# Attention start-up: constant fills of the key stack and padded value buffer moved into the pipelined steps under their own semaphores, and two setup loads moved to another issuing engine

A Trainium2 kernel in raw Bass, reviewed for correctness before it was run.

## The reference

~~~python
import numpy as np
import jax
import jax.numpy as jnp
def _softmax(x, axis=-1):
    return jax.nn.softmax(x, axis=axis)
def _gelu(x):
    return jax.nn.gelu(x, approximate=True)
def _silu(x):
    return jax.nn.silu(x)
def _sigmoid(x):
    return jax.nn.sigmoid(x)
def _layernorm(x, axis=-1, eps=1e-05):
    m = jnp.mean(x, axis=axis, keepdims=True)
    v = jnp.var(x, axis=axis, keepdims=True)
    return (x - m) / jnp.sqrt(v + eps)
def _scatter_add(tgt, idx, src, axis=0):
    return tgt.at[idx].add(src)
def _segment_sum(src, seg, n):
    return jax.ops.segment_sum(src, seg, n)
kernel_name = 'mk_seq_preln_d2_jaxref_r8_16e28b'
def setup_inputs(seed: int=0):
    np.random.seed(seed)
    _w = jnp.asarray
    def _L0_attn_setup():
        import jax, jax.numpy as jnp
        import numpy as np
        NUM_HEAD = 16
        HIDDEN = 128
        HEAD_DIM = HIDDEN // NUM_HEAD
        key = jax.random.key(seed)
        k1, k2, k3, k4, k5 = jax.random.split(key, 5)
        scale = 0.02
        x = jax.random.normal(k1, (2, 256, HIDDEN), dtype=jnp.float32)
        w_in = jax.random.normal(k2, (3 * HIDDEN, HIDDEN), dtype=jnp.float32) * scale
        b_in = jax.random.normal(k3, (3 * HIDDEN,), dtype=jnp.float32) * scale
        w_out = jax.random.normal(k4, (HIDDEN, HIDDEN), dtype=jnp.float32) * scale
        b_out = jax.random.normal(k5, (HIDDEN,), dtype=jnp.float32) * scale
        return {'x': x, 'w_in': w_in, 'b_in': b_in, 'w_out': w_out, 'b_out': b_out}
    _L0_attn_in = _L0_attn_setup()
    def _L0_ffn_setup():
        import jax, jax.numpy as jnp
        import numpy as np
        E = 8
        D = 128
        DO = 128
        R = 64
        H = 32
        B, T = (8, 256)
        key = jax.random.key(seed)
        ks = jax.random.split(key, 12)
        s = lambda k, shape, fan: jax.random.normal(k, shape, jnp.float32) / np.sqrt(fan)
        return {'x': jax.random.normal(ks[0], (B, T, D), jnp.float32), 'W_base': s(ks[1], (D, DO), D), 'b_base': jnp.zeros((DO,), jnp.float32), 'Wd1': s(ks[2], (E, D, H), D), 'bd1': jnp.zeros((E, H), jnp.float32), 'Wd2': s(ks[3], (E, H, D), H), 'bd2': jnp.zeros((E, D), jnp.float32), 'Wa_down': s(ks[4], (E, D, R), D), 'ba_down': jnp.zeros((E, R), jnp.float32), 'Wa_up': s(ks[5], (E, R, DO), R), 'ba_up': jnp.zeros((E, DO), jnp.float32)}
    _L0_ffn_in = _L0_ffn_setup()
    def _L1_attn_setup():
        import jax, jax.numpy as jnp
        import numpy as np
        N_EMBD = 128
        N_HEAD = 16
        HEAD_DIM = N_EMBD // N_HEAD
        def _rope_tables(T, dim):
            inv_freq = 1.0 / 10000.0 ** (jnp.arange(0, dim, 2, dtype=jnp.float32) / dim)
            t = jnp.arange(T, dtype=jnp.float32)
            freqs = jnp.einsum('i,j->ij', t, inv_freq)
            emb = jnp.concatenate([freqs, freqs], axis=-1)
            return (jnp.cos(emb), jnp.sin(emb))
        def _apply_rope(x, cos, sin):
            x1, x2 = jnp.split(x, 2, axis=-1)
            rotated = jnp.concatenate([-x2, x1], axis=-1)
            return x * cos + rotated * sin
        key = jax.random.key(seed)
        k1, k2, k3 = jax.random.split(key, 3)
        B, T = (4, 256)
        scale = 1.0 / np.sqrt(N_EMBD)
        x = jax.random.normal(k1, (B, T, N_EMBD), dtype=jnp.float32)
        W_attn = jax.random.normal(k2, (N_EMBD, 3 * N_EMBD), dtype=jnp.float32) * scale
        W_proj = jax.random.normal(k3, (N_EMBD, N_EMBD), dtype=jnp.float32) * scale
        return {'x': x, 'W_attn': W_attn, 'W_proj': W_proj}
    _L1_attn_in = _L1_attn_setup()
    def _L1_ffn_setup():
        import jax, jax.numpy as jnp
        import numpy as np
        DIM = 128
        def _reference_tuple_inner(x, W_r, W_k, W_v, mu_r, mu_k):
            B, T, C = x.shape
            x_prev = jnp.concatenate([jnp.zeros((B, 1, C), x.dtype), x[:, :-1, :]], axis=1)
            xr = mu_r * x + (1.0 - mu_r) * x_prev
            xk = mu_k * x + (1.0 - mu_k) * x_prev
            r = jax.nn.sigmoid(jnp.einsum('btc,dc->btd', xr, W_r))
            k = jnp.einsum('btc,dc->btd', xk, W_k)
            k_act = jnp.square(jax.nn.relu(k))
            out = r * jnp.einsum('btc,dc->btd', k_act, W_v)
            new_state = x[:, -1, :]
            return (out, new_state)
        key = jax.random.key(seed)
        ks = jax.random.split(key, 6)
        B, T, C = (8, 256, DIM)
        x = jax.random.normal(ks[0], (B, T, C), dtype=jnp.float32)
        s = 1.0 / np.sqrt(C)
        W_r = jax.random.uniform(ks[1], (C, C), jnp.float32, -s, s)
        W_k = jax.random.uniform(ks[2], (C, C), jnp.float32, -s, s)
        W_v = jax.random.uniform(ks[3], (C, C), jnp.float32, -s, s)
        mu_r = jax.random.uniform(ks[4], (C,), jnp.float32)
        mu_k = jax.random.uniform(ks[5], (C,), jnp.float32)
        return {'x': x, 'W_r': W_r, 'W_k': W_k, 'W_v': W_v, 'mu_r': mu_r, 'mu_k': mu_k}
    _L1_ffn_in = _L1_ffn_setup()
    _d = {'L0_attn_x': _L0_attn_in['x'], 'L0_attn_w_in': _L0_attn_in['w_in'], 'L0_attn_b_in': _L0_attn_in['b_in'], 'L0_attn_w_out': _L0_attn_in['w_out'], 'L0_attn_b_out': _L0_attn_in['b_out'], 'L0_ffn_W_base': _L0_ffn_in['W_base'], 'L0_ffn_b_base': _L0_ffn_in['b_base'], 'L0_ffn_Wd1': _L0_ffn_in['Wd1'], 'L0_ffn_bd1': _L0_ffn_in['bd1'], 'L0_ffn_Wd2': _L0_ffn_in['Wd2'], 'L0_ffn_bd2': _L0_ffn_in['bd2'], 'L0_ffn_Wa_down': _L0_ffn_in['Wa_down'], 'L0_ffn_ba_down': _L0_ffn_in['ba_down'], 'L0_ffn_Wa_up': _L0_ffn_in['Wa_up'], 'L0_ffn_ba_up': _L0_ffn_in['ba_up'], 'L1_attn_W_attn': _L1_attn_in['W_attn'], 'L1_attn_W_proj': _L1_attn_in['W_proj'], 'L1_ffn_W_r': _L1_ffn_in['W_r'], 'L1_ffn_W_k': _L1_ffn_in['W_k'], 'L1_ffn_W_v': _L1_ffn_in['W_v'], 'L1_ffn_mu_r': _L1_ffn_in['mu_r'], 'L1_ffn_mu_k': _L1_ffn_in['mu_k']}
    _x0 = _d['L0_attn_x']
    _d['L0_attn_x'] = jax.random.normal(jax.random.fold_in(jax.random.key(seed), 1), (32, 256, 128), dtype=_x0.dtype)
    del _x0
    return _d
def reference(L0_attn_x, L0_attn_w_in, L0_attn_b_in, L0_attn_w_out, L0_attn_b_out, L0_ffn_W_base, L0_ffn_b_base, L0_ffn_Wd1, L0_ffn_bd1, L0_ffn_Wd2, L0_ffn_bd2, L0_ffn_Wa_down, L0_ffn_ba_down, L0_ffn_Wa_up, L0_ffn_ba_up, L1_attn_W_attn, L1_attn_W_proj, L1_ffn_W_r, L1_ffn_W_k, L1_ffn_W_v, L1_ffn_mu_r, L1_ffn_mu_k):
    def _L0_attn_ref(x, w_in, b_in, w_out, b_out):
        import jax, jax.numpy as jnp
        import numpy as np
        NUM_HEAD = 16
        HIDDEN = 128
        HEAD_DIM = HIDDEN // NUM_HEAD
        B, S, D = x.shape
        qkv = x @ w_in.T + b_in
        q, k, v = jnp.split(qkv, 3, axis=-1)
        def heads(t):
            return t.reshape(B, S, NUM_HEAD, HEAD_DIM).transpose(0, 2, 1, 3)
        q, k, v = (heads(q), heads(k), heads(v))
        scores = jnp.einsum('bhqd,bhkd->bhqk', q, k) / jnp.sqrt(jnp.asarray(HEAD_DIM, dtype=x.dtype))
        attn = jax.nn.softmax(scores, axis=-1)
        out = jnp.einsum('bhqk,bhkd->bhqd', attn, v)
        out = out.transpose(0, 2, 1, 3).reshape(B, S, D)
        return out @ w_out.T + b_out
    def _L0_ffn_ref(x, W_base, b_base, Wd1, bd1, Wd2, bd2, Wa_down, ba_down, Wa_up, ba_up):
        import jax, jax.numpy as jnp
        import numpy as np
        E = 8
        D = 128
        DO = 128
        R = 64
        H = 32
        B, T = (8, 256)
        base = jnp.einsum('btd,do->bto', x, W_base) + b_base
        h = jax.nn.relu(jnp.einsum('btd,edh->ebth', x, Wd1) + bd1[:, None, None, :])
        recon = jnp.einsum('ebth,ehd->ebtd', h, Wd2) + bd2[:, None, None, :]
        losses = jnp.mean((recon - x[None]) ** 2, axis=(2, 3))
        idx = jnp.argmin(losses, axis=0)
        a = jax.nn.relu(jnp.einsum('btd,bdr->btr', x, Wa_down[idx]) + ba_down[idx][:, None, :])
        adapter_out = jnp.einsum('btr,bro->bto', a, Wa_up[idx]) + ba_up[idx][:, None, :]
        return base + adapter_out
    def _L1_attn_ref(x, W_attn, W_proj):
        import jax, jax.numpy as jnp
        import numpy as np
        N_EMBD = 128
        N_HEAD = 16
        HEAD_DIM = N_EMBD // N_HEAD
        def _rope_tables(T, dim):
            inv_freq = 1.0 / 10000.0 ** (jnp.arange(0, dim, 2, dtype=jnp.float32) / dim)
            t = jnp.arange(T, dtype=jnp.float32)
            freqs = jnp.einsum('i,j->ij', t, inv_freq)
            emb = jnp.concatenate([freqs, freqs], axis=-1)
            return (jnp.cos(emb), jnp.sin(emb))
        def _apply_rope(x, cos, sin):
            x1, x2 = jnp.split(x, 2, axis=-1)
            rotated = jnp.concatenate([-x2, x1], axis=-1)
            return x * cos + rotated * sin
        B, T, C = x.shape
        H, D = (N_HEAD, HEAD_DIM)
        qkv = x @ W_attn
        q, k, v = jnp.split(qkv, 3, axis=-1)
        q = q.reshape(B, T, H, D).transpose(0, 2, 1, 3)
        k = k.reshape(B, T, H, D).transpose(0, 2, 1, 3)
        v = v.reshape(B, T, H, D).transpose(0, 2, 1, 3)
        cos, sin = _rope_tables(T, D)
        q = _apply_rope(q, cos, sin)
        k = _apply_rope(k, cos, sin)
        att = jnp.einsum('bhqd,bhkd->bhqk', q, k) * (1.0 / np.sqrt(D))
        causal = jnp.tril(jnp.ones((T, T), dtype=bool))
        att = jnp.where(causal, att, -jnp.inf)
        att = jax.nn.softmax(att, axis=-1)
        y = jnp.einsum('bhqk,bhkd->bhqd', att, v)
        y = y.transpose(0, 2, 1, 3).reshape(B, T, C)
        return y @ W_proj
    def _L1_ffn_ref(x, W_r, W_k, W_v, mu_r, mu_k):
        import jax, jax.numpy as jnp
        import numpy as np
        DIM = 128
        def _reference_tuple_inner(x, W_r, W_k, W_v, mu_r, mu_k):
            B, T, C = x.shape
            x_prev = jnp.concatenate([jnp.zeros((B, 1, C), x.dtype), x[:, :-1, :]], axis=1)
            xr = mu_r * x + (1.0 - mu_r) * x_prev
            xk = mu_k * x + (1.0 - mu_k) * x_prev
            r = jax.nn.sigmoid(jnp.einsum('btc,dc->btd', xr, W_r))
            k = jnp.einsum('btc,dc->btd', xk, W_k)
            k_act = jnp.square(jax.nn.relu(k))
            out = r * jnp.einsum('btc,dc->btd', k_act, W_v)
            new_state = x[:, -1, :]
            return (out, new_state)
        return _reference_tuple_inner(x, W_r, W_k, W_v, mu_r, mu_k)[0]
    x = L0_attn_x
    x = x + _L0_attn_ref(_layernorm(x, axis=-1), L0_attn_w_in, L0_attn_b_in, L0_attn_w_out, L0_attn_b_out)
    x = x + _L0_ffn_ref(_layernorm(x, axis=-1), L0_ffn_W_base, L0_ffn_b_base, L0_ffn_Wd1, L0_ffn_bd1, L0_ffn_Wd2, L0_ffn_bd2, L0_ffn_Wa_down, L0_ffn_ba_down, L0_ffn_Wa_up, L0_ffn_ba_up)
    x = x + _L1_attn_ref(_layernorm(x, axis=-1), L1_attn_W_attn, L1_attn_W_proj)
    x = x + _L1_ffn_ref(_layernorm(x, axis=-1), L1_ffn_W_r, L1_ffn_W_k, L1_ffn_W_v, L1_ffn_mu_r, L1_ffn_mu_k)
    return x
_drawn_inputs = setup_inputs
def setup_inputs(seed=0):
    import zlib
    import numpy as np
    out = dict(_drawn_inputs(seed))
    spreads = {'L0_ffn_b_base': (0.0, 0.1),
     'L0_ffn_bd1': (0.0, 0.1),
     'L0_ffn_bd2': (0.0, 0.1),
     'L0_ffn_ba_down': (0.0, 0.1),
     'L0_ffn_ba_up': (0.0, 0.1)}
    factors = {'L1_ffn_W_r': 4.267, 'L1_ffn_mu_r': 8.0}
    for name, (base, spread) in spreads.items():
        noise = np.random.default_rng([zlib.crc32(name.encode()), seed]).standard_normal(out[name].shape)
        drawn = base * np.exp(spread * noise) if base else spread * noise
        out[name] = jnp.asarray(drawn.astype(out[name].dtype))
    for name, factor in factors.items():
        out[name] = (out[name] * factor).astype(out[name].dtype)
    return out
~~~

## The kernel before

This version passed the check below.

Parts that the change does not touch are left out, as marked.

~~~python
import numpy as np
import concourse.bass as bass
from concourse import mybir
from contextlib import ExitStack
F32, BF16, U32 = mybir.dt.float32, mybir.dt.bfloat16, mybir.dt.uint32
ALU, ACT, AX = mybir.AluOpType, mybir.ActivationFunctionType, mybir.AxisListType
NB, T, D = 32, 256, 128
P = 128
NT = T // P
H, HD = 16, 8
NPART = 3
KROWS = NPART * NPART * HD
MROWS = NPART
NBUF = 3
X_FIRST = 4
EPS = 1e-5
class Seq:
    def __init__(self, const, turn=None, per_turn=0):
        self.const, self.turn, self.per_turn = const, turn, per_turn
    def __add__(self, k):
        return Seq(self.const + k, self.turn, self.per_turn)
    def __sub__(self, k):
# ... lines 23 to 34 left out
def upto_in_buffer(b, nbuf, per):
    turns = b.const // nbuf
    return (turns + 1) * per if b.turn is None else b.turn * per + (turns + 1) * per
def run_steps(eng, step, first, last, behind=2, ahead=3, nbuf=NBUF):
    n = (NB - ahead - behind) // nbuf * nbuf
    for s in range(first, behind):
# ... lines 41 to 46 left out
def attention(nc, name, x_sb, loading, w, causal):
    NBUF = 4
# ... lines 49 to 62 left out
    NA, NBC, NG = len(a_chunks), len(b_chunks), len(group_last)
    NP = 6 if causal else 8
    assert NBC % NP == 0 and NA % 2 == 0 and NBC % 2 == 0
    group_of = [next(g for g in range(NG) if group_last[g] >= c) for c in range(NBC)]
    LATE, PV_LATE = 4, 3
    NPOS = NBC + LATE
# ... lines 69 to 72 left out
    RECIP_T, NORMALISE = (9, 9) if causal else (10, 11)
    if causal:
        PROJECT_Q, PROJECT_K, ROPE, ROPE_SUM, PROJECT_V, VALUE = 2, 3, (3, 4), 12, 6, 8
        MOVE_QK, ROUND1, REST1, ROUND2, REST2 = 4, 13, 14, 0, 2
        STATS, RSTD, SPLIT_MAX, OUT_PROJECT, UPDATE, CENTRE = 10, 11, 12, 13, 13, 13
    else:
        PROJECT_Q, PROJECT_K, ROPE, ROPE_SUM, PROJECT_V, VALUE = 3, 3, (4, 4), 5, 5, 6
        MOVE_QK, ROUND1, REST1, ROUND2, REST2 = 3, 12, 13, 0, 1
        STATS, RSTD, SPLIT_MAX, OUT_PROJECT, UPDATE, CENTRE = 13, 15, 16, 17, 18, 17
    OUT_0 = at[NG // 2 - 1] + 1
    scratch = nc.dram_tensor(f"{name}_scratch", (NBUF, 3 * NPART - 1, P, T), BF16).ap()
    ctx = ExitStack()
    with ctx:
        def sb(nm, shape, dt=F32):
            return ctx.enter_context(nc.sbuf_tensor(f"{name}_{nm}", shape, dt))
        def sem(nm):
            return ctx.enter_context(nc.semaphore(f"{name}_{nm}"))
# ... lines 90 to 99 left out
        qstack = sb("qstack", [P, NBUF, H * T], BF16)
        kstack = sb("kstack", [P, NBUF, H * T], BF16)
        vpad = sb("vpad", [P, NBUF, NT, H * 32])
        negmax = sb("negmax", [P, NBUF, NT, H])
        mresid = sb("mresid", [P, NT, H])
# ... lines 105 to 111 left out
        def bank(nm):
            return ctx.enter_context(nc.psum_tensor(f"{name}_{nm}", [P, 512], F32))
# ... lines 114 to 118 left out
        stats_done, meanvar_done, vareps_done, rstd_done, xn_done = map(
            sem, ("stats_done", "meanvar_done", "vareps_done", "rstd_done", "xn_done"))
        xnT_in_m0, xnT_ready = sem("xnT_in_m0"), sem("xnT_ready")
        q_in_m1, k_in_m0, qk_moved, qk_ready = sem("q_in_m1"), sem("k_in_m0"), sem("qk_moved"), sem("qk_ready")
        v_in_psum, v_ready = sem("v_in_psum"), sem("v_ready")
        part_rounded, part_taken, parts_ready, stacks_loaded = map(
            sem, ("part_rounded", "part_taken", "parts_ready", "stacks_loaded"))
        a_scored, a_maxed = sem("a_scored"), sem("a_maxed")
        msplit_step, mparts_ready, maxT_in_m0, maxT_ready, maxrow_loaded = map(
            sem, ("msplit_step", "mparts_ready", "maxT_in_m0", "maxT_ready", "maxrow_loaded"))
        b_scored, exp_done, probs_ready = sem("b_scored"), sem("exp_done"), sem("probs_ready")
        if not causal:
            probs_ready = exp_done
        pv_done, out_moved = sem("pv_done"), sem("out_moved")
        recip_spread = sem("recip_spread")
        den_in_o1, recip_done, recip_in_o1, normed = map(sem, ("den_in_o1", "recip_done", "recip_in_o1", "normed"))
        y_in_psum, x_updated, consts_set = sem("y_in_psum"), sem("x_updated"), sem("consts_set")
        def stack_rows(n, which):
            ap = scratch[n, which * NPART, :, :]
            return bass.AP(ap.tensor, ap.offset,
                           [[which * P * T, NPART], [H * T, NPART * HD], [1, H * T]])
        def strided_pairs(pairs):
            ap = pairs[:, :, 0:HD]
            dims = [list(x) for x in ap.ap]
            return bass.AP(ap.tensor, ap.offset, [dims[0], dims[1], [48, 2], dims[2]])
        parts_stored = sem("parts_stored")
        NSTACK = 2
        apart = sem("apart")
        block = ctx.enter_context(nc.Block())
        @block.sync
        def _(sp):
            def step(s, r):
                b, n = s + 2, (r + 2) % NBUF
                if live(b):
                    sp.wait_ge(parts_ready, upto(b))
                    sp.sem_inc(apart, 1)
                    if begun(b - NBUF):
                        sp.wait_ge(b_scored, upto(b - NBUF, NBC))
                        sp.sem_inc(apart, 1)
                    for slot, first, count in ((0, 0, 2 * NPART), (2 * NPART, NPART, NPART - 1)):
                        sp.dma_start(scratch[n, slot:slot + count, :, :].rearrange("a p t -> p a t"),
                                     parts[:, n % 2, first:first + count, :]).then_inc(parts_stored, 16)
                    sp.wait_ge(parts_stored, b.times(32, 32))
                    sp.sem_inc(apart, 1)
                    if begun(b - 1):
                        sp.wait_ge(stacks_loaded, upto(b - 1, 16 * NSTACK))
                        sp.sem_inc(apart, 1)
                    sp.dma_start(qstack[0:KROWS, n, :], stack_rows(n, 0)).then_inc(stacks_loaded, 16)
                    sp.dma_start(kstack[0:KROWS, n, :], stack_rows(n, 1)).then_inc(stacks_loaded, 16)
                b, n = s + 1, (r + 1) % NBUF
                if live(b):
                    sp.wait_ge(maxT_ready, upto(b))
                    sp.sem_inc(apart, 1)
                    dst = qstack[KROWS:KROWS + MROWS, n, :].rearrange("p (h t) -> p h t", h=H)
                    sp.dma_start(dst, maxT[:, n, :]).then_inc(maxrow_loaded, 16)
            sp.wait_ge(consts_set, 4)
            run_steps(sp, step, -3, NB - 2, ahead=4, nbuf=NBUF)
            if loading is not None:
                sp.wait_ge(loading["late"], 16)
        @block.gpsimd
        def _(pool):
            nc.gpsimd.memset(kstack[64:P, :, :], 1.0).then_inc(consts_set, 1)
            pool.wait_ge(consts_set, 1)
            nc.gpsimd.memset(vpad[:, :, :, :], 0.0).then_inc(consts_set, 1)
            pool.wait_ge(consts_set, 2)
            pairs = vpad[:, :, :, :].rearrange("p n t (g u) -> p (n t) g u", u=64)
            nc.gpsimd.memset(pairs[:, :, :, 8:16], 1.0).then_inc(consts_set, 1)
            nc.gpsimd.memset(pairs[:, :, :, 56:64], 1.0).then_inc(consts_set, 1)
            def mask(b, c):
                region, ab, kt, groups, q0 = b_chunks[c]
                pool.wait_ge(exp_done, upto(b, NBC, c + 1))
                pool.sem_inc(apart, 1)
                n = len(groups)
                tile = probs[:, c % NP, :].rearrange("p (g q) -> p g q", g=n)[:, :, 0:P]
                nc.gpsimd.affine_select(out=tile, in_=tile, compare_op=ALU.is_ge, fill=0.0, base=0,
                                        pattern=[[0, n], [1, P]], channel_multiplier=-1)\
                    .then_inc(probs_ready, 1)
            def rest1(s, r):
                b, n = s + 3, (r + 3) % NBUF
                if live(b):
                    if begun(b - 1):
                        pool.wait_ge(parts_ready, upto(b - 1))
                    pool.wait_ge(part_rounded, upto(b, 2, 1))
                    nc.gpsimd.tensor_tensor(resid[:, :, :], qk[:, n % 2, :, :], parts[:, n % 2, 0::NPART, :],
                                            ALU.subtract).then_inc(part_taken, 1)
            def rest2(s, r):
                b, n = s + 2, (r + 2) % NBUF
                if live(b):
                    pool.wait_ge(part_rounded, upto(b, 2))
                    nc.gpsimd.tensor_tensor(parts[:, n % 2, 2::NPART, :], resid[:, :, :],
                                            parts[:, n % 2, 1::NPART, :], ALU.subtract).then_inc(parts_ready, 1)
            def inverse_spread(s, r):
                b, n = s + 4, r
                if live(b):
                    pool.wait_ge(meanvar_done, upto(b, NT))
                    pool.sem_inc(apart, 1)
                    nc.gpsimd.tensor_scalar(vareps[:, n, :], meanvar[:, n, :, 1], EPS, None, ALU.add).then_inc(vareps_done, 1)
                    pool.wait_ge(vareps_done, b.times(1, 1))
                    pool.sem_inc(apart, 1)
                    nc.gpsimd.tensor_tensor(rstd[:, n, :], vareps[:, n, :], w["neghalf"][:, 0:NT], ALU.pow)\
                        .then_inc(rstd_done, 1)
            def split_max(s, r):
# ... lines 221 to 223 left out
                pool.wait_ge(a_maxed, upto(b, NA))
                pool.sem_inc(apart, 1)
                m = [mparts[:, n, :, i, :] for i in range(NPART)]
                src = negmax[:, n, :, :]
                nc.gpsimd.tensor_copy(m[0], src).then_inc(msplit_step, 1)
                pool.wait_ge(msplit_step, b.times(3, 1))
                pool.sem_inc(apart, 1)
                nc.gpsimd.tensor_tensor(mresid[:, :, :], src, m[0], ALU.subtract).then_inc(msplit_step, 1)
                pool.wait_ge(msplit_step, b.times(3, 2))
                pool.sem_inc(apart, 1)
                nc.gpsimd.tensor_copy(m[1], mresid[:, :, :]).then_inc(msplit_step, 1)
                pool.wait_ge(msplit_step, b.times(3, 3))
                pool.sem_inc(apart, 1)
                nc.gpsimd.tensor_tensor(m[2], mresid[:, :, :], m[1], ALU.subtract).then_inc(mparts_ready, 1)
            def step(s, r):
                for p in range(NPOS):
                    if p == SPREAD and not causal and live(s - 1):
                        pool.wait_ge(recip_done, upto(s - 1))
                        if begun(s - 2):
# ... lines 243 to 245 left out
                        ones = bass.AP(one.tensor, one.offset, [list(one.ap[0]), [0, NT * H], [0, 16]])
                        nc.gpsimd.tensor_tensor(recip16[:, :, :].rearrange("p a (h c) -> p (a h) c", c=16), each16,
                                                ones, ALU.mult).then_inc(recip_spread, 1)
                    if p == SPLIT_MAX:
                        split_max(s, r)
                    if causal and p >= LATE and live(s):
                        mask(s, p - LATE)
                    if p == REST1 and not causal:
                        rest1(s, r)
                    if p == REST2 and not causal:
                        rest2(s, r)
                    if p == RSTD:
                        inverse_spread(s, r)
            run_steps(pool, step, -4, NB, ahead=4, nbuf=NBUF)
        @block.scalar
        def _(act):
            def move_out(b, n, region):
                if live(b):
                    act.wait_ge(pv_done, upto(b, NG, (region + 1) * NG // 2))
                    nc.scalar.activation(outT[:, n % 2, region * T:(region + 1) * T], bank_o[region][:, 0:T],
                                         ACT.Copy).then_inc(out_moved, 1)
            def exponential(s, r, c):
                if live(s):
                    act.wait_ge(b_scored, upto(s, NBC, c + 1))
                    if c >= NP:
                        act.wait_ge(pv_done, upto(s, NG, group_of[c - NP] + 1))
# ... lines 272 to 276 left out
            def step(s, r):
                b, n = s + 3, (r + 3) % NBUF
                for p in range(NPOS):
                    if p == TRANSPOSE_X and live(b):
                        act.wait_ge(xnT_in_m0, upto(b))
                        nc.scalar.activation(xnT[:, n % 2, :], m0[:, 0:T], ACT.Copy).then_inc(xnT_ready, 1)
                    if p == NPOS - 1 and live(s + 1):
                        act.wait_ge(maxT_in_m0, upto(s + 1))
                        nc.scalar.activation(maxT[:, (r + 1) % NBUF, :], maxT_ps, ACT.Copy).then_inc(maxT_ready, 1)
                    if p == OUT_1:
                        move_out(s - 1, (r - 1) % NBUF, 1)
                    if p >= LATE:
                        exponential(s, r, p - LATE)
                    if p == MOVE_QK and live(b) and not causal:
                        act.wait_ge(q_in_m1, upto(b))
                        nc.scalar.activation(qk[:, n % 2, 0, :], m1[:, 0:T], ACT.Identity,
                                             bias=w["bq_scaled"][:, :], scale=float(HD) ** -0.5).then_inc(qk_ready, 1)
                        nc.scalar.activation(qk[:, n % 2, 1, :], m1[:, T:2 * T], ACT.Identity, bias=w["bk"][:, :])\
                            .then_inc(qk_ready, 1)
                    if p == VALUE and live(b) and causal:
                        act.wait_ge(v_in_psum, upto(b))
                        for t in range(NT):
                            dst = strided_pairs(vpad[:, n, t, :].rearrange("p (g u) -> p g u", u=64))
                            src = m0[:, t * P:(t + 1) * P].rearrange("p (g a d) -> p g a d", a=2, d=HD)
                            nc.scalar.activation(dst, src, ACT.Copy).then_inc(v_ready, 1)
                    if p == ROUND1 and live(b):
                        act.wait_ge(qk_ready, upto(b, 2))
                        if begun(b - 2):
                            act.wait_ge(parts_stored, upto(b - 2, 32))
                        nc.scalar.activation(parts[:, n % 2, 0::NPART, :], qk[:, n % 2, :, :], ACT.Copy)\
                            .then_inc(part_rounded, 1)
                    if p == ROUND2 and live(s + 2):
                        act.wait_ge(part_taken, upto(s + 2))
                        nc.scalar.activation(parts[:, (r + 2) % 2, 1::NPART, :], resid[:, :, :], ACT.Copy)\
                            .then_inc(part_rounded, 1)
                    if p == SPREAD and causal and live(s - 1):
                        act.wait_ge(recip_done, upto(s - 1))
                        if begun(s - 2):
# ... lines 315 to 323 left out
        def _(dve):
# ... lines 325 to 332 left out
            def spread(s, r):
                b, n = s + 4, r
                if live(b):
                    if loading is not None and b.turn is None and b.const == X_FIRST:
                        dve.wait_ge(loading["x_rest"], 16)
                    for t in range(NT):
                        nc.vector.bn_stats(stats[:, n, t, :], x_sb[:, bass.ds(b.times(T, t * P), P)])\
                            .then_inc(stats_done, 1)
                    dve.wait_ge(stats_done, upto(b, NT))
                    dve.sem_inc(apart, 1)
                    for t in range(NT):
                        nc.vector.bn_aggr(meanvar[:, n, t, :], stats[:, n, t, :]).then_inc(meanvar_done, 1)
# ... lines 345 to 354 left out
            def rope(s, r, i):
                b = s + 3
                if live(b) and causal:
                    dve.wait_ge((q_in_m1, k_in_m0)[i], upto(b))
                    if begun(b - 1):
# ... lines 360 to 362 left out
            def rope_sum(s, r):
                b, n = s + 3, (r + 3) % NBUF
                if live(b) and causal:
                    dve.wait_ge(qk_moved, upto(b, 2))
                    nc.vector.tensor_tensor(qk[:, n % 2, :, :], roped[:, :, 0, :], roped[:, :, 1, :], ALU.add)\
# ... lines 368 to 373 left out
                    dve.wait_ge(part_rounded, upto(b, 2, 1))
                    nc.vector.tensor_tensor(resid[:, :, :], qk[:, n % 2, :, :], parts[:, n % 2, 0::NPART, :],
                                            ALU.subtract).then_inc(part_taken, 1)
            def rest2(s, r):
                b, n = s + 2, (r + 2) % NBUF
                if live(b):
                    dve.wait_ge(part_rounded, upto(b, 2))
                    nc.vector.tensor_tensor(parts[:, n % 2, 2::NPART, :], resid[:, :, :],
                                            parts[:, n % 2, 1::NPART, :], ALU.subtract).then_inc(parts_ready, 1)
            def value(s, r):
                b, n = s + 3, (r + 3) % NBUF
                if live(b) and not causal:
                    dve.wait_ge(v_in_psum, upto(b))
                    for t in range(NT):
                        dst = strided_pairs(vpad[:, n, t, :].rearrange("p (g u) -> p g u", u=64))
                        src = m0[:, t * P:(t + 1) * P].rearrange("p (g a d) -> p g a d", a=2, d=HD)
                        bias = w["bv"][:, :].rearrange("p (g a d) -> p g a d", a=2, d=HD)
                        nc.vector.tensor_tensor(dst, src, bias, ALU.add).then_inc(v_ready, 1)
            def invert(s, r):
                b, n = s - 1, (r - 1) % NBUF
                if live(b):
                    dve.wait_ge(den_in_o1, upto(b))
                    nc.vector.reciprocal(recip[:, n % 2, :], bank_o[1][:, 0:NT * H]).then_inc(recip_done, 1)
            def normalise(s, r):
                b, n = s - 1, (r - 1) % NBUF
# ... lines 399 to 401 left out
            def update(s, r):
                b = s - 1
                if live(b):
                    dve.wait_ge(y_in_psum, upto(b))
                    tile = x_sb[:, bass.ds(b.times(T), T)]
                    nc.vector.tensor_tensor(tile, m1[:, 0:T], tile, ALU.add).then_inc(x_updated, 1)
            def step(s, r):
                for p in range(NPOS):
                    for i in range(2):
                        if causal and p == ROPE[i]:
                            rope(s, r, i)
                    if p == INVERT:
# ... lines 414 to 420 left out
                    if p == ROPE_SUM:
                        rope_sum(s, r)
                    if p == UPDATE:
                        update(s, r)
                    if p == REST1 and causal:
                        rest1(s, r)
                    if p == REST2 and causal:
                        rest2(s, r)
                    if p == STATS:
                        spread(s, r)
                    if p == CENTRE:
                        centre(s, r)
            dve.wait_ge(consts_set, 4)
            if loading is not None:
                dve.wait_ge(loading["x_first"], 16)
            run_steps(dve, step, -4, NB, ahead=4, nbuf=NBUF)
        @block.tensor
        def _(pe):
            def score_a(b, n, c):
                if not live(b):
                    return
                if c == 0:
                    pe.wait_ge(stacks_loaded, upto(b, 16 * NSTACK))
                qt, heads, keys = a_chunks[c]
                if c >= 2:
# ... lines 446 to 454 left out
                for i, h in enumerate(heads):
                    last = nc.tensor.matmul(
                        ps[:, i * keys:(i + 1) * keys],
                        qstack[0:KROWS, n, h * T + qt * P:h * T + qt * P + P],
                        kstack[0:KROWS, n, h * T:h * T + keys],
                        start=not causal, stop=True, skip_group_check=causal)
                last.then_inc(a_scored, 1)
            def score_b(b, n, c):
# ... lines 463 to 473 left out
                for i, j in enumerate(groups):
                    h = region * 8 + j * 2 + ab
                    last = nc.tensor.matmul(
                        bank_b[c % 2][:, i * nq:(i + 1) * nq],
                        kstack[0:KROWS + MROWS, n, h * T + kt * P:h * T + kt * P + P],
                        qstack[0:KROWS + MROWS, n, h * T + q0:(h + 1) * T], start=True, stop=True)
                last.then_inc(b_scored, 1)
            def weigh(b, n, g):
# ... lines 482 to 486 left out
                if g % (NG // 2) == 0:
                    if begun(b - 1):
                        pe.wait_ge(out_moved, upto(b - 1, 2, region + 1))
                    if region == 1 and begun(b - 1):
                        pe.wait_ge(normed, upto(b - 1))
                pe.wait_ge(probs_ready, upto(b, NBC, group_last[g] + 1))
                nq = T - q0
                for j in range(4):
                    h = region * 8 + j * 2 + ab
                    c = next(c for c in range(NBC) if b_chunks[c][:3] == (region, ab, kt) and j in b_chunks[c][3])
                    i = j - b_chunks[c][3][0]
                    last = nc.tensor.matmul(
# ... lines 499 to 514 left out
            def project_q(s, r):
                b, n = s + 3, (r + 3) % NBUF
                if live(b):
                    pe.wait_ge(xnT_ready, upto(b))
                    if begun(s - 2):
                        pe.wait_ge(x_updated, upto(s - 2))
                    nc.tensor.matmul(m1[:, 0:T], w["wq"][:, :], xnT[:, n % 2, :], start=True, stop=True)
                    nc.tensor.matmul(m1[:, T:2 * T], w["wqrot" if causal else "wk"][:, :], xnT[:, n % 2, :],
# ... lines 523 to 558 left out
            def project_out(s, r):
                b, n = s - 1, (r - 1) % NBUF
                if live(b):
                    pe.wait_ge(normed, upto(b))
                    pe.wait_ge(qk_moved if causal else qk_ready, upto(s + 3, 2))
                    for t in range(NT):
                        for region in range(2):
                            last = nc.tensor.matmul(
                                m1[:, t * P:(t + 1) * P],
                                outTn[:, n % 2, region * T + t * P:region * T + (t + 1) * P],
                                w["wo"][:, region, :], start=(region == 0), stop=(region == 1))
                    last.then_inc(y_in_psum, 1)
            def transpose_max(s, r):
                b, n = s + 1, (r + 1) % NBUF
                if live(b):
                    pe.wait_ge(v_ready, upto(s + 3, NT))
                    pe.wait_ge(mparts_ready, upto(b))
                    pe.sem_inc(apart, 1)
                    for t in range(NT):
                        last = nc.tensor.transpose(
# ... lines 579 to 595 left out
                    if p == OUT_PROJECT:
                        project_out(s, r)
                    if p == NPOS - 1:
                        transpose_max(s, r)
                    if p < NA:
                        score_a(s + 1, (r + 1) % NBUF, p)
                    if p >= LATE:
                        score_b(s, r, p - LATE)
                    for g in pv_before[p]:
                        weigh(s - 1, (r - 1) % NBUF, g)
                    for g in pv_now[p]:
                        weigh(s, r, g)
            pe.wait_ge(consts_set, 4)
            run_steps(pe, step, -3, NB, ahead=4, nbuf=NBUF)
def expert_ffn(nc, x_sb, w, wa_down, ba_down, wa_up, ba_up):
    NBF = 6
    E, HE, R = 8, 32, 64
    XC, OC, H1C, HXW = P, 2 * P, 2 * P + 1, 3 * P + 1
    MC = 2 * P + 1
    ctx = ExitStack()
    with ctx:
        def sb(nm, shape, dt=F32):
            return ctx.enter_context(nc.sbuf_tensor(f"f0_{nm}", shape, dt))
        def sem(nm):
            return ctx.enter_context(nc.semaphore(f"f0_{nm}"))
# ... lines 621 to 637 left out
        def bank(nm):
            return ctx.enter_context(nc.psum_tensor(f"f0_{nm}", [P, 512], F32))
        ps_x, ps_h, ps_g, ps_l, ps_d, ps_y = (bank("x"), bank("h"), [bank("g0"), bank("g1")], bank("l"),
                                             bank("d"), bank("y"))
        stats_done, meanvar_done, vareps_done, rstd_done, xn_done = map(
            sem, ("stats_done", "meanvar_done", "vareps_done", "rstd_done", "xn_done"))
        xnT_in_psum, xnT_ready, h_in_psum, h_biased, h_ready = map(
            sem, ("xnT_in_psum", "xnT_ready", "h_in_psum", "h_biased", "h_ready"))
        moments_in_psum, moments_weighed, loss_in_psum, loss_moved, best_found, expert_known = map(
            sem, ("moments_in_psum", "moments_weighed", "loss_in_psum", "loss_moved", "best_found",
                  "expert_known"))
        down_in_psum, hid_ready, y_in_psum, x_updated, consts_set = map(
            sem, ("down_in_psum", "hid_ready", "y_in_psum", "x_updated", "consts_set"))
        adapter_loaded = [sem(f"adapter_loaded{n}") for n in range(NBF)]
        base_loaded, apart = sem("base_loaded"), sem("apart")
        NCONST = 2
        block = ctx.enter_context(nc.Block())
        def steps(eng, step, first, last):
            run_steps(eng, step, first, last, behind=6, ahead=3, nbuf=NBF)
        @block.sync
        def _(sp):
# ... lines 659 to 661 left out
            def step(s, n):
                if not live(s):
                    return
                sp.wait_ge(expert_known, upto(s))
                sp.sem_inc(apart, 1)
                if begun(s - NBF):
                    sp.wait_ge(y_in_psum, upto(s - NBF))
                    sp.sem_inc(apart, 1)
                e = sp.value_load(best_at[0:1, n, 0:1], min_val=0, max_val=E - 1)
                sp.dma_start(wd_sel[:, n, :], wa_down[bass.ds(e * D, D), :]).then_inc(adapter_loaded[n], 16)
# ... lines 672 to 676 left out
        def _(pool):
            nc.gpsimd.memset(hx[:, :, :, OC:OC + 1], 1.0).then_inc(consts_set, 1)
            pool.wait_ge(consts_set, 1)
            nc.gpsimd.memset(hidT[R:R + 2, :, :], 1.0).then_inc(consts_set, 1)
            def step(s, n):
                b, n = s + 3, (n + 3) % NBF
# ... lines 683 to 692 left out
        def _(act):
            def step(s, r):
# ... lines 695 to 705 left out
                if live(b):
# ... lines 707 to 709 left out
                    for t in range(NT):
# ... lines 711 to 713 left out
                        nc.scalar.activation(dst, hpre[:, n, t, :].rearrange("p (g h) -> p g h", g=2),
                                             ACT.Relu).then_inc(h_ready, 1)
            act.wait_ge(consts_set, NCONST)
            steps(act, step, -1, NB + 2)
        @block.vector
        def _(dve):
# ... lines 720 to 739 left out
            def step(s, r):
# ... lines 741 to 765 left out
                if live(b):
                    dve.wait_ge(y_in_psum, upto(b))
                    tile = x_sb[:, bass.ds(b.times(T), T)]
                    nc.vector.tensor_tensor(tile, ps_y[:, 0:T], tile, ALU.add).then_inc(x_updated, 1)
            dve.wait_ge(consts_set, NCONST)
            steps(dve, step, -3, NB + 2)
        @block.tensor
        def _(pe):
            def step(s, r):
# ... lines 775 to 808 left out
                if live(b):
                    pe.wait_ge(hid_ready, upto(b))
                    if begun(b - 1):
                        pe.wait_ge(x_updated, upto(b - 1))
                    for t in range(NT):
                        nc.tensor.matmul(ps_y[:, t * P:(t + 1) * P], xnT[:, m, t * P:(t + 1) * P],
                                         w["w_base"][:, :], start=True, stop=False)
                        last = nc.tensor.matmul(ps_y[:, t * P:(t + 1) * P], hidT[:, m, t * P:(t + 1) * P],
                                                wu_sel[:, m, :], start=False, stop=True)
                    last.then_inc(y_in_psum, 1)
                if live(s):
                    pe.wait_ge(moments_weighed, upto(s, 2))
# ... lines 821 to 827 left out
                    nc.tensor.matmul(ps_l[0:1, 0:E], w["ones"][0:1, 0:1], w["neg_bias_loss"][:, :],
                                     start=False, stop=True).then_inc(loss_in_psum, 1)
            pe.wait_ge(consts_set, NCONST)
            steps(pe, step, -1, NB + 2)
def channel_mix(nc, x_sb, w, out):
    ctx = ExitStack()
    with ctx:
        def sb(nm, shape, dt=F32):
            return ctx.enter_context(nc.sbuf_tensor(f"f1_{nm}", shape, dt))
        def sem(nm):
            return ctx.enter_context(nc.semaphore(f"f1_{nm}"))
        def bank(nm):
            return ctx.enter_context(nc.psum_tensor(f"f1_{nm}", [P, 512], F32))
# ... lines 841 to 863 left out
        block = ctx.enter_context(nc.Block())
        def steps(eng, step, first, last):
            run_steps(eng, step, first, last, behind=2, ahead=2)
        @block.sync
# ... lines 868 to 878 left out
        def _(pool):
            nc.gpsimd.memset(xnT[:, :, 0:1], 0.0).then_inc(consts_set, 1)
            def step(s, r):
                b, n = s + 1, (r + 1) % NBUF
# ... lines 883 to 897 left out
        def _(act):
            def step(s, r):
# ... lines 900 to 903 left out
                if live(s):
# ... lines 905 to 910 left out
                    nc.scalar.activation(k_act[:, r, :], relu_k[:, r, :], ACT.Square).then_inc(k_ready, 1)
            act.wait_ge(consts_set, 1)
            steps(act, step, -1, NB)
        @block.vector
# ... lines 915 to 953 left out
        def _(pe):
            def step(s, r):
# ... lines 956 to 972 left out
                if live(s):
# ... lines 974 to 983 left out
                    last.then_inc(r_in_psum, 1)
            pe.wait_ge(consts_set, 1)
            steps(pe, step, -1, NB)
def transformer_kernel(nc, a, out):
    E, HE = 8, 32
    ctx = ExitStack()
    with ctx:
        def sb(nm, shape, dt=F32):
            return ctx.enter_context(nc.sbuf_tensor(nm, shape, dt))
        x_sb = sb("x_sb", [P, NB * NT * D])
        loading = {nm: ctx.enter_context(nc.semaphore(f"{nm}_loaded")) for nm in ("x_first", "x_rest", "late")}
        w = {nm: sb(nm, shape) for nm, shape in (
            ("l0_bv", [P, P]), ("bd1", [P, NT, E * HE]), ("l0_bq_scaled", [P, 1]))}
        packed = {part: sb(f"w_{part}", list(a["w_" + part].shape)) for part in ("first", "late")}
        for part, tile in packed.items():
            at = 0
            for nm, shape in a["_" + part]:
# ... lines 1001 to 1015 left out
        with inner:
            bd2T_sq = inner.enter_context(nc.sbuf_tensor("bd2T_sq", [P, E], F32))
            w2b2 = inner.enter_context(nc.sbuf_tensor("w2b2", [P, 2, E], F32))
            w2b2_sum = inner.enter_context(nc.sbuf_tensor("w2b2_sum", [P, 2], F32))
            ps = [inner.enter_context(nc.psum_tensor(f"setup{i}", [P, 512], F32)) for i in range(4)]
            loaded, squared, products, tables = (inner.enter_context(nc.semaphore(nm)) for nm in
                                                 ("loaded", "squared", "products", "tables"))
            block = inner.enter_context(nc.Block())
            loads = [(packed["first"][:, :], a["w_first"])]
            for nm in ("l0_bv", "bd1"):
                row = a[nm + "_row"]
                n = row.shape[1]
                dst = w[nm]
                if nm == "bd1":
                    loads += [(dst[:, t, :], row.partition_broadcast(P)) for t in range(NT)]
                else:
                    loads.append((dst[:, :], row.partition_broadcast(P)))
            x_v = a["x"].rearrange("(n p) d -> p n d", p=P)
            x_t = x_sb[:, :].rearrange("p (n d) -> p n d", d=D)
            first = X_FIRST * NT
            @block.sync
            def _(sp):
                sp.dma_start(*loads[0]).then_inc(loaded, 16)
                sp.dma_start(x_t[:, 0:first, :], x_v[:, 0:first, :]).then_inc(loading["x_first"], 16)
                sp.dma_start(x_t[:, first:, :], x_v[:, first:, :]).then_inc(loading["x_rest"], 16)
                sp.dma_start(packed["late"][:, :], a["w_late"]).then_inc(loading["late"], 16)
            @block.scalar
            def _(act):
                for dst, src in loads[1:]:
                    act.dma_start(dst, src).then_inc(loaded, 16)
            @block.vector
            def _(dve):
                dve.wait_ge(loaded, 16 * len(loads))
                nc.vector.tensor_tensor(bd2T_sq[:, :], w["bd2T"][:, :], w["bd2T"][:, :], ALU.mult)\
                    .then_inc(squared, 1)
                nc.vector.tensor_copy(w["ident_bf"][:, :], w["ident"][:, :])
                for i in range(4):
                    nc.vector.tensor_copy(w["mask"][:, i, :], w["mask_f"][:, :])
                nc.vector.tensor_scalar(w["l0_bq_scaled"][:, :], w["l0_bq"][:, :], float(HD) ** -0.5, None, ALU.mult)
                nc.vector.tensor_scalar(w["neg_expert"][:, :, :], w["expert_of"][:, :, :], -1.0, None, ALU.mult)
                nc.vector.tensor_scalar(w["twice_bd2T"][:, :], w["bd2T"][:, :], 2.0, None, ALU.mult)
                dve.wait_ge(products, 1)
                nc.vector.tensor_scalar(w["neg_bias_loss"][:, :], ps[3][0:1, 0:E], -float(T), None, ALU.mult)
# ... lines 1059 to 1081 left out
        w["b_base_dram"] = a["b_base"]
        attention(nc, "a0", x_sb, loading,
                  shared | {nm[3:]: w[nm] for nm in w if nm.startswith("l0_")}, causal=False)
        expert_ffn(nc, x_sb, w, a["wa_down"], a["ba_down"], a["wa_up"], a["ba_up"])
        attention(nc, "a1", x_sb, None, shared | {nm[3:]: w[nm] for nm in w if nm.startswith("l1_")}, causal=True)
        channel_mix(nc, x_sb, w, out)
def kernel(**inputs):
# ... lines 1089 to 1092 left out
    E, HE = 8, 32
    dh = np.arange(P).reshape(H, HD).T.reshape(-1)
    rot = np.arange(P).reshape(H, 2, HD // 2)[:, ::-1].reshape(-1)
    def padded_out(wT, bias=None):
        z = np.zeros((2, 4, 2, 16, P), wT.dtype)
        z[:, :, :, 0:HD] = wT.reshape(2, 4, 2, HD, P)
        if bias is not None:
            z[0, 0, 0, HD] = bias
        return z.reshape(2, P, P).transpose(1, 0, 2)
# ... lines 1102 to 1145 left out
    for name, v in arr.items():
        v = np.ascontiguousarray(v)
        arrays[f"in_{name}_dram"] = v
        aps[name] = nc.dram_tensor(f"in_{name}_dram", v.shape, mybir.dt.from_np(v.dtype), kind="ExternalInput").ap()
    out = nc.dram_tensor("out_0_dram", (NB * T, D), F32, kind="ExternalOutput").ap()
# ... lines 1151 to 1154 left out
~~~

## The change

Both attention stages used to hold the sync, vector and tensor engines at `consts_set` until GpSimd had filled all of `kstack`'s ones rows and all of `vpad`. The change splits that gate. GpSimd fills one `kstack` slot at the end of each of its first four steps and counts it on `k_ones_set`, while VectorE fills `vpad` once at the end of its first step and counts it on `vpad_set`, and each first consumer waits only for what it needs. The loads of the rest of x and of the late weights are issued from the scalar engine, so that the sync engine is free sooner.

~~~diff
--- before.py
+++ after.py
@@ -131,9 +131,10 @@
             probs_ready = exp_done
         pv_done, out_moved = sem("pv_done"), sem("out_moved")
         recip_spread = sem("recip_spread")
         den_in_o1, recip_done, recip_in_o1, normed = map(sem, ("den_in_o1", "recip_done", "recip_in_o1", "normed"))
-        y_in_psum, x_updated, consts_set = sem("y_in_psum"), sem("x_updated"), sem("consts_set")
+        y_in_psum, x_updated = sem("y_in_psum"), sem("x_updated")
+        k_ones_set, vpad_set = sem("k_ones_set"), sem("vpad_set")
         def stack_rows(n, which):
             ap = scratch[n, which * NPART, :, :]
             return bass.AP(ap.tensor, ap.offset,
                            [[which * P * T, NPART], [H * T, NPART * HD], [1, H * T]])
@@ -159,8 +160,11 @@
                         sp.dma_start(scratch[n, slot:slot + count, :, :].rearrange("a p t -> p a t"),
                                      parts[:, n % 2, first:first + count, :]).then_inc(parts_stored, 16)
                     sp.wait_ge(parts_stored, b.times(32, 32))
                     sp.sem_inc(apart, 1)
+                    if b.turn is None and b.const < NBUF:
+                        sp.wait_ge(k_ones_set, b.const + 1)
+                        sp.sem_inc(apart, 1)
                     if begun(b - 1):
                         sp.wait_ge(stacks_loaded, upto(b - 1, 16 * NSTACK))
                         sp.sem_inc(apart, 1)
                     sp.dma_start(qstack[0:KROWS, n, :], stack_rows(n, 0)).then_inc(stacks_loaded, 16)
@@ -170,21 +174,13 @@
                     sp.wait_ge(maxT_ready, upto(b))
                     sp.sem_inc(apart, 1)
                     dst = qstack[KROWS:KROWS + MROWS, n, :].rearrange("p (h t) -> p h t", h=H)
                     sp.dma_start(dst, maxT[:, n, :]).then_inc(maxrow_loaded, 16)
-            sp.wait_ge(consts_set, 4)
             run_steps(sp, step, -3, NB - 2, ahead=4, nbuf=NBUF)
             if loading is not None:
                 sp.wait_ge(loading["late"], 16)
         @block.gpsimd
         def _(pool):
-            nc.gpsimd.memset(kstack[64:P, :, :], 1.0).then_inc(consts_set, 1)
-            pool.wait_ge(consts_set, 1)
-            nc.gpsimd.memset(vpad[:, :, :, :], 0.0).then_inc(consts_set, 1)
-            pool.wait_ge(consts_set, 2)
-            pairs = vpad[:, :, :, :].rearrange("p n t (g u) -> p (n t) g u", u=64)
-            nc.gpsimd.memset(pairs[:, :, :, 8:16], 1.0).then_inc(consts_set, 1)
-            nc.gpsimd.memset(pairs[:, :, :, 56:64], 1.0).then_inc(consts_set, 1)
             def mask(b, c):
                 region, ab, kt, groups, q0 = b_chunks[c]
                 pool.wait_ge(exp_done, upto(b, NBC, c + 1))
                 pool.sem_inc(apart, 1)
@@ -255,8 +251,10 @@
                     if p == REST2 and not causal:
                         rest2(s, r)
                     if p == RSTD:
                         inverse_spread(s, r)
+                if s.turn is None and s.const + 4 < NBUF:
+                    nc.gpsimd.memset(kstack[64:P, s.const + 4, :], 1.0).then_inc(k_ones_set, 1)
             run_steps(pool, step, -4, NB, ahead=4, nbuf=NBUF)
         @block.scalar
         def _(act):
             def move_out(b, n, region):
@@ -293,8 +291,10 @@
                                              bias=w["bq_scaled"][:, :], scale=float(HD) ** -0.5).then_inc(qk_ready, 1)
                         nc.scalar.activation(qk[:, n % 2, 1, :], m1[:, T:2 * T], ACT.Identity, bias=w["bk"][:, :])\
                             .then_inc(qk_ready, 1)
                     if p == VALUE and live(b) and causal:
+                        if b.turn is None and b.const == 0:
+                            act.wait_ge(vpad_set, 3)
                         act.wait_ge(v_in_psum, upto(b))
                         for t in range(NT):
                             dst = strided_pairs(vpad[:, n, t, :].rearrange("p (g u) -> p g u", u=64))
                             src = m0[:, t * P:(t + 1) * P].rearrange("p (g a d) -> p g a d", a=2, d=HD)
@@ -382,8 +382,10 @@
                                             parts[:, n % 2, 1::NPART, :], ALU.subtract).then_inc(parts_ready, 1)
             def value(s, r):
                 b, n = s + 3, (r + 3) % NBUF
                 if live(b) and not causal:
+                    if b.turn is None and b.const == 0:
+                        dve.wait_ge(vpad_set, 3)
                     dve.wait_ge(v_in_psum, upto(b))
                     for t in range(NT):
                         dst = strided_pairs(vpad[:, n, t, :].rearrange("p (g u) -> p g u", u=64))
                         src = m0[:, t * P:(t + 1) * P].rearrange("p (g a d) -> p g a d", a=2, d=HD)
@@ -429,9 +431,14 @@
                     if p == STATS:
                         spread(s, r)
                     if p == CENTRE:
                         centre(s, r)
-            dve.wait_ge(consts_set, 4)
+                if s.turn is None and s.const == -4:
+                    pairs = vpad[:, :, :, :].rearrange("p n t (g u) -> p (n t) g u", u=64)
+                    nc.vector.memset(vpad[:, :, :, :], 0.0).then_inc(vpad_set, 1)
+                    dve.wait_ge(vpad_set, 1)
+                    nc.vector.memset(pairs[:, :, :, 8:16], 1.0).then_inc(vpad_set, 1)
+                    nc.vector.memset(pairs[:, :, :, 56:64], 1.0).then_inc(vpad_set, 1)
             if loading is not None:
                 dve.wait_ge(loading["x_first"], 16)
             run_steps(dve, step, -4, NB, ahead=4, nbuf=NBUF)
         @block.tensor
@@ -604,9 +611,8 @@
                     for g in pv_before[p]:
                         weigh(s - 1, (r - 1) % NBUF, g)
                     for g in pv_now[p]:
                         weigh(s, r, g)
-            pe.wait_ge(consts_set, 4)
             run_steps(pe, step, -3, NB, ahead=4, nbuf=NBUF)
 def expert_ffn(nc, x_sb, w, wa_down, ba_down, wa_up, ba_up):
     NBF = 6
     E, HE, R = 8, 32, 64
@@ -1036,14 +1042,14 @@
             @block.sync
             def _(sp):
                 sp.dma_start(*loads[0]).then_inc(loaded, 16)
                 sp.dma_start(x_t[:, 0:first, :], x_v[:, 0:first, :]).then_inc(loading["x_first"], 16)
-                sp.dma_start(x_t[:, first:, :], x_v[:, first:, :]).then_inc(loading["x_rest"], 16)
-                sp.dma_start(packed["late"][:, :], a["w_late"]).then_inc(loading["late"], 16)
             @block.scalar
             def _(act):
                 for dst, src in loads[1:]:
                     act.dma_start(dst, src).then_inc(loaded, 16)
+                act.dma_start(x_t[:, first:, :], x_v[:, first:, :]).then_inc(loading["x_rest"], 16)
+                act.dma_start(packed["late"][:, :], a["w_late"]).then_inc(loading["late"], 16)
             @block.vector
             def _(dve):
                 dve.wait_ge(loaded, 16 * len(loads))
                 nc.vector.tensor_tensor(bd2T_sq[:, :], w["bd2T"][:, :], w["bd2T"][:, :], ALU.mult)\
~~~

## The check

The check is the build for the chip, then a run in the instruction-level simulator with its race detector on. The run must end, and the outputs must be finite and agree with the reference within bounds. The ways it can end:

A. it passes
B. a data race: two accesses to the same memory (SBUF, PSUM or DRAM) that nothing orders, a PSUM bank conflict among them
C. a semaphore race: a wait that different increments can meet, or an increment or clear that is not ordered with a wait and can change what the wait sees
D. deadlock or hang: instructions wait on each other for ever, whether the build finds the cycle, the simulator stops, or the run times out
E. NaN or inf turns up in an output or on the way
F. wrong values: finite, but they differ from the reference by more than the check allows
G. a read of memory that was never written or still holds another tile's data, or an access out of bounds
H. the build refuses the kernel: no space, an operand or instruction that the hardware rules do not allow, or a check of the builder such as low-precision accumulation
I. the chip stops the program with an error

## The review, before the run

**`kstack` ones against the stack loads.** GpSimd writes rows 64..127 of slot `s.const + 4`, and the load writes rows 0..71 (KROWS = 3·3·8 = 72), so rows 64..71 overlap and order matters.
- With `run_steps(pool, step, -4, ...)` and `behind=2`, the prologue runs s = -4..1. The memsets therefore fall at s = -4, -3, -2, -1 for slots 0..3, and `k_ones_set` ends at 4.
- The sync engine handles b = s + 2 from s = -3, so b = 0..3 all fall in its prologue with `turn` None. Slot n equals b mod 4.
- It waits `k_ones_set >= b.const + 1` before either load. All increments come from one in-order engine, so count b+1 means slots 0..b are done. `probs_ready` is already waited on at partial counts in the same way.
- Loop trips carry a turn, and the tail starts at s = 2 + 24 = 26, so no later trip refills a slot or repeats the wait.

**TensorE reading rows 72..74.** TensorE no longer waits for the fill directly. The chain is memset, `k_ones_set`, sync wait, DMA issue, `stacks_loaded`, then the wait in `score_a` at c == 0, which comes before `score_b` of the same b. The order is transitive through the DMA's issuer. Slots 1..3 are filled while slot 0 may be in use, but the bytes are disjoint.

**`vpad`.** The zero fill and the two ones fills overlap. `dve.wait_ge(vpad_set, 1)` separates them, and only the zero fill can bring the count to 1. This wait is likely needed: the Trainium skill's page "VectorE: DVE Perf Modes" says that the drain between vector instructions does not make a same-engine read-after-write safe, though it does not speak of a write after a write, as here.
- The two ones fills touch columns 8:16 and 56:64 of each 64, so they are disjoint. The values go to 0:8 and 48:56.
- The first value write waits for 3, on VectorE when not causal and on ScalarE when causal. Later batches follow on the same engine.
- TensorE is ordered through `v_ready`: `transpose_max` at step s - 1 waits for batch s + 2, so `weigh(s)` is covered.

**Deadlock, not causal.**
- GpSimd's step -4 waits only for `meanvar_done` of batch 0 and for its own `vareps_done`, so slot 0 is filled early.
- Slot 3 follows `split_max` of batch 0 in step -1, which needs `a_maxed`, hence `stacks_loaded` of batch 0, hence only `k_ones_set >= 1`.
- The sync engine needs count 4 only at s = 1. There is no cycle.

**Deadlock, causal.** ScalarE's VALUE at s = -3 waits for `vpad_set` 3. VectorE signals that at the end of s = -4, after `centre`, which depends only on GpSimd's `rstd_done` of the same step. `mask` starts at s = 0. There is no cycle.

**Moved loads.** `x_rest` and `late` keep one semaphore and one DMA each. VectorE still waits for `x_rest` at batch 4 (s = 0, prologue), and the sync engine still waits for `late` at the end of the first attention. `loaded` is still waited at its full total. By the Trainium skill's page "DMA: Bandwidth & Descriptors", issuing engines share the same DMA engines, so only issue time changes; nothing relied on queue order.

**Other checks.**
- Semaphores grow by one.
- `apart` has no waiter.
- The memset shapes are the former ones, with at most three free dimensions.
- Values and dtypes are unchanged, so numerics are too.
- Reuse of `vpad` and `kstack` after batch 3 keeps its old guards.
- Weights from setup never depended on `consts_set`, which ordered only GpSimd's fills.

**Least trust.** The indirect ordering of `kstack` rows 72..74 deserves the least trust, because it now rests on transitivity through a DMA instead of a direct wait. After it comes any use of the removed name `consts_set` in lines not shown, such as the start of the attention's ScalarE program. The old kernel did not need such a wait there, since `v_in_psum` came from a TensorE that had already waited.

Chances: A 88%, B 4%, C 2%, D 2%, E 0.5%, F 1%, G 1%, H 1%, I 0.5%.

Forecast: A

## The result

The version failed with a data race.

~~~text
RaceCondition: Serialization hazard (Pool instruction with Q7 core 4 writing SBUF partitions 64-79 then Pool instruction with Q7 core 0 writing SBUF partitions 64-79): the earlier instruction is Pool instruction #7 and engine Pool is only synchronized with Pool instructions through #6 when the current instruction issues; two Q7 cores both reading, or both writing, the same 16 SBUF partitions at the same time can corrupt data and hang the Pool engine (seen on trn2 hardware). Make the Pool engine wait for the earlier instruction's completion before it issues the current one.
Earlier instruction:
I-343 :  PL TensorTensor out=[dt.float32@a0_rstd_set:[[8, 128], [1, 2]]] in=[dt.float32@a0_vareps_set:[[8, 128], [1, 2]], dt.float32@w_first_set+1426:[[1573, 128], [1, 2]]] op=AluOpType.pow  update:S[a0_rstd_done]++1
Current instruction:
I-344 :  PL Memset out=[dt.bfloat16@a0_kstack_set+1048576:[[16384, 64], [1, 4096]]] mode=Const constant=16256  update:S[a0_k_ones_set]++1
~~~

## The repair

A later version passed the same check. Against the failing version:

~~~diff
--- before.py
+++ after.py
@@ -246,20 +246,22 @@
                         split_max(s, r)
                     if causal and p >= LATE and live(s):
                         mask(s, p - LATE)
                     if p == REST1 and not causal:
                         rest1(s, r)
                     if p == REST2 and not causal:
                         rest2(s, r)
                     if p == RSTD:
                         inverse_spread(s, r)
-                if s.turn is None and s.const + 4 < NBUF:
-                    nc.gpsimd.memset(kstack[64:P, s.const + 4, :], 1.0).then_inc(k_ones_set, 1)
+                        if s.turn is None and s.const + 4 < NBUF:
+                            pool.wait_ge(rstd_done, s.const + 5)
+                            nc.gpsimd.memset(kstack[64:P, s.const + 4, :], 1.0).then_inc(k_ones_set, 1)
+                            pool.wait_ge(k_ones_set, s.const + 5)
             run_steps(pool, step, -4, NB, ahead=4, nbuf=NBUF)
         @block.scalar
         def _(act):
             def move_out(b, n, region):
                 if live(b):
                     act.wait_ge(pv_done, upto(b, NG, (region + 1) * NG // 2))
                     nc.scalar.activation(outT[:, n % 2, region * T:(region + 1) * T], bank_o[region][:, 0:T],
                                          ACT.Copy).then_inc(out_moved, 1)
             def exponential(s, r, c):
~~~

## Why

The fault is in where the `kstack` fill now sits in GpSimd's program, with no completion wait on either side of it:

`nc.gpsimd.memset(kstack[64:P, s.const + 4, :], 1.0).then_inc(k_ones_set, 1)`

In the first step, s = -4, `inverse_spread` handles batch s + 4 = 0. It waits on `vareps_done` and then issues the `ALU.pow` that writes `rstd` on all 128 partitions and increments `rstd_done`. That is I-343 in the message.

`rest1` (batch s + 3 = -1) and `rest2` (batch -2) have no live batch in this step, and both stand before RSTD in it. `split_max` stands after RSTD; its guard is left out, but the consecutive ids I-343 and I-344 fit its issuing nothing here. The fill therefore follows the power directly, with no wait between them.

The fill's offset confirms the trip. One `kstack` row holds 4 · 4096 = 16384 elements, and 64 · 16384 = 1048576, so I-344 writes slot 0 from partition 64.

The two instructions share no byte: one writes `rstd`, the other `kstack`. What they share is a group of partitions reached by different Q7 cores. The message has core 4 write partitions 64-79 for the 128-partition power, and core 0 write the same partitions for the fill that starts at partition 64. This fits a split among cores that counts from the instruction's start partition.

The Trainium skill's page "GPSIMD Engine Reference" says that consecutive Pool instructions are no barrier between the cores, so core 0 may start the fill while core 4 is still in the power. The message says that Pool is synchronized only through #6, the power being #7. That fits the `vareps_done` wait, which covers the instruction before the power and not the power itself.

The other side of the fill was open too. In step -3, `rest1` works on batch 0 over all partitions and waits on `part_rounded`, not on `k_ones_set`. By reading the code, the same pattern recurs at each of the four fills in both attentions. The run stopped at the first, so the others were not reported.

The version before had the fill as the block's first Pool instruction, followed by `pool.wait_ge(consts_set, 1)`. The next instruction there filled `vpad`, a different buffer. The change removed that wait along with the gate. It stood after the fill, so keeping it would not have closed the reported pair.

In the repair, three things act together:
- The fill moves under `if p == RSTD:`, directly after `inverse_spread`, so the Pool instruction before it is always that power. At the end of the step, at s = -1, `split_max` (position 16 after RSTD at 15 when not causal, 12 after 11 when causal) could have come last instead; its guard is among the left-out lines.
- `pool.wait_ge(rstd_done, s.const + 5)` waits for the power. `rstd_done` rises once per batch, so it stands at 1 after batch 0, and the wait asks for -4 + 5 = 1.
- `pool.wait_ge(k_ones_set, s.const + 5)` waits for the fill itself before any later Pool instruction.

These are real completion waits on the producing instructions, as the message demands, so they cure the hazard. No line of the repair is unrelated. Each awaited increment comes from a Pool instruction issued just before, so the waits add no cycle, and the repaired version passed.

The evidence does not settle whether either wait alone would pass (not run). By the reasoning above, the first closes the reported pair and the second closes the pair with the following instruction.

## On a chip

The tool message says that two Q7 cores writing the same 16 partitions at once can corrupt data and hang the Pool engine, and that this was seen on trn2 hardware, so the fault would be a real risk on a chip. This kernel was not run on one, and how often the two cores would overlap in time is not shown.

## The review in hindsight

The review forecast a pass and gave B 4%. It followed the fill forward to its consumers, and noted for deadlock that slot 3 follows `split_max`, but did not ask whether a completion wait separated the fill from the Pool instructions just before and just after it.

What failed is an omission. "All increments come from one in-order engine, so count b+1 means slots 0..b are done" holds: an increment comes when all eight cores have finished, each core takes its instructions in order, and the repaired kernel keeps that wait. "but the bytes are disjoint" was about filling slots 1..3 while slot 0 is in use, and the result does not refute it. The order between Pool's own consecutive instructions was not examined. The review applied the missing-drain rule to VectorE and did not ask the same question of the Pool cores. "The memset shapes are the former ones" also passed over a change: the fill went from all slots to one slot, and it gained new neighbours.

Two places in the code hinted at the rule. The deleted `pool.wait_ge(consts_set, 1)` stood between fills of `kstack[64:P, :, :]` and `vpad`, which share no bytes. `expert_ffn` has the same form: a fill of `hx`, then `pool.wait_ge(consts_set, 1)`, then `memset(hidT[R:R + 2, :, :], 1.0)` with R = 64. The two `vpad` ones fills, both from partition 0, had no wait between them. That contrast hints at the start partition without stating the rule, and it was open to reading before any run.

## What to carry to other kernels

When a GpSimd instruction that starts at a partition other than 0 is moved or added, list the Pool instructions just before and just after it and check that a completion wait separates each pair. Do this even if the buffers differ, because two Q7 cores both reading, or both writing, the same 16 partitions at the same time is a hazard in itself. When a change deletes a same-engine wait between accesses to unrelated buffers, find out what the wait ordered before accepting the deletion.
